# Transformer layer with rotary attention, shared expert and routed experts

A Trainium2 kernel in raw Bass, and a series of changes to it. Each change is traced through the code, then its result is given.

The kernel runs attention, a norm with routing, the shared expert with dispatch, the routed experts and a final combine as phases, each with one instruction stream per engine ordered by semaphores. The shared expert works on pairs of row tiles: `shared.up` and `shared.down` run on the tensor queue, the hidden activations are split into high and low parts, and `shared.add` on the vector queue adds the result into `m.acc`. `D` is 256 and `HC` is 8; `TILES` is 32, the only multiple of 16 above 20 for which every wait on `shared.added` in `combine` follows the add it waits for. Ten early pairs run in `shared_and_dispatch`, and `combine` runs the other six, from tile 20 on. In `combine` the vector queue reads tile i of `m.acc` in slot i, adds the two gathered expert rows, and feeds the final normalisation, whose buffers are rings of eight.

## The inputs

The reference program's inputs, by name, type and shape:

~~~text
L0_attn_x: float32 [8, 512, 256]
L0_attn_Wqkv: float32 [256, 768]
L0_attn_Wo: float32 [256, 256]
L0_ffn_norm_weight: float32 [256]
L0_ffn_router_w: float32 [8, 256]
L0_ffn_sw1: float32 [256, 1024]
L0_ffn_sb1: float32 [1024]
L0_ffn_sw2: float32 [1024, 256]
L0_ffn_sb2: float32 [256]
L0_ffn_ew1: float32 [8, 256, 1024]
L0_ffn_eb1: float32 [8, 1024]
L0_ffn_ew2: float32 [8, 1024, 256]
L0_ffn_eb2: float32 [8, 256]
~~~

## The kernel

This version passes the check below. Parts that the changes do not touch are left out, as marked.

~~~python
from contextlib import ExitStack
import concourse.bass as bass
from concourse import mybir
import numpy as np
F32 = mybir.dt.float32
F32R = mybir.dt.float32r
BF16 = mybir.dt.bfloat16
U32 = mybir.dt.uint32
I32 = mybir.dt.int32
ALU = mybir.AluOpType
ACT = mybir.ActivationFunctionType
AX_X = mybir.AxisListType.X
P = 128
class Steps:
    def __init__(self, nc, ctx, tag):
        self.nc, self.ctx, self.tag = nc, ctx, tag
    def sb(self, name, shape, dt):
        return self.ctx.enter_context(self.nc.sbuf_tensor(f"{self.tag}_{name}", shape, dt))
    def ps(self, name, shape, dt):
        return self.ctx.enter_context(self.nc.psum_tensor(f"{self.tag}_{name}", shape, dt))
    def sem(self, name):
        return self.ctx.enter_context(self.nc.semaphore(f"{self.tag}_{name}"))
def attention(nc, xT, Wqkv, rope_cos, rope_sin, attn_out, slots_x):
    D, T = xT.shape
    DH, L = rope_cos.shape[2], P * rope_cos.shape[1]
    H = D // DH
    B = T // L
    NT = L // P
    DC = D // P
    G = 4
    HG = H // G
    U = G * NT
    NG = B * HG
    TERMS = 6
    KR = TERMS * DH
    SCALE = float(DH) ** -0.5
    A_LEAD = U + 4
    BODY = 2 * HG
    FIRST = 1
    PASSES = (NG - FIRST - 1) // BODY
    HEAD, TAIL = FIRST, FIRST + PASSES * BODY
    QK_LEAD, V_LEAD = 6, 4
    T_LEAD = A_LEAD + 8
    PROJECT_QK, ROPE, COPY_OUT, TURN_OUT, NORM_OUT = (1, 2), (2, 3, 4), 4, 7, (9, 10)
    PROJECT_V, COPY_V, SPLIT_MAX, TURN_MAX, COPY_MAX = 11, 12, 12, (13, 15), (14, U)
    PIECE_1, PIECE_2, SPREAD, SPLIT_X = 7, 11, 0, 12
    ADD_PV = 2
    RING = 4
    PR = 8
    assert NT == HG and NG % BODY == 0 and U == 16
    Q_PIECES, K_PIECES = (1, 1, 1, 2, 2, 3), (1, 2, 3, 1, 2, 1)
    assert len(Q_PIECES) == len(K_PIECES) == TERMS
    with ExitStack() as ctx:
        a = Steps(nc, ctx, "att")
        w = a.sb("w", [P, DC, 3 * D], F32)
        cos = a.sb("cos", [P, NT, DH], F32)
        sin = a.sb("sin", [P, NT, DH], F32)
        xt = a.sb("xt", [P, 2, DC, L], F32)
        wh = a.sb("wh", [P, DC, 3 * D], F32R)
        wl = a.sb("wl", [P, DC, 3 * D], F32R)
        xh = a.sb("xh", [P, 2, DC, L], F32R)
        xl = a.sb("xl", [P, 2, DC, L], F32R)
        zero = a.sb("zero", [P, 2048], F32)
        ident = a.sb("ident", [P, P], BF16)
        identf = a.sb("identf", [P, P], F32)
        stack = a.sb("stack", [P, 2, NT, 2, H, KR], BF16)
        qk = a.sb("qk", [P, RING, G, 2, L], BF16)
        V = a.sb("V", [P, 2, NT, H, 32], F32)
        prob = a.sb("prob", [P, PR, L], F32)
        mx = a.sb("mx", [P, 2, U], F32)
        mrest = a.sb("mrest", [P, U], F32)
        mstk = a.sb("mstk", [P, U, 32], BF16)
        rc = a.sb("rc", [P, 2 * D], F32)
        rs = a.sb("rs", [P, 2 * D], F32)
        rr = a.sb("rr", [P, 2 * D], F32)
        r1 = a.sb("r1", [P, 2 * D], F32)
        oT = a.sb("oT", [P, L], F32)
        rden = a.sb("rden", [P, U], F32)
        ob = a.sb("ob", [P, 2, NT, D], F32)
        psA = [a.ps(f"psA{i}", [P, L], F32) for i in range(3)]
        A_BANK = [0, 1, 2] * 5 + [1]
        psB = [a.ps(f"psB{i}", [P, L], F32) for i in range(2)]
        psV = a.ps("psV", [P, L], F32)
        psT = a.ps("psT", [P, 2, L], BF16)
        psX = a.ps("psX", [P, 512], F32)
        psXt = psX[:, :].bitcast(BF16)
        s_w = a.sem("w_loaded")
        s_x = [a.sem(f"x_loaded{i}") for i in range(2)]
        s_wh, s_wl = a.sem("w_hi"), a.sem("w_lo")
        s_xh, s_xl = a.sem("x_hi"), a.sem("x_lo")
        s_const = a.sem("constants")
        s_init = a.sem("init")
        s_zero = a.sem("slots_zeroed")
        s_amm = a.sem("score_rows")
        s_max = a.sem("row_max")
        s_bmm = a.sem("score_cols")
        s_exp = a.sem("probs")
        s_pv = a.sem("pv")
        s_oev = a.sem("o_copied")
        s_otr = a.sem("o_turned")
        s_onrm = a.sem("o_normed")
        s_ost = [a.sem(f"o_stored{i}") for i in range(2)]
        s_tmm = a.sem("head_turned")
        s_tev = a.sem("head_ready")
        s_msp = a.sem("max_split")
        s_mtr = a.sem("max_turned")
# ... lines 107 to 119 left out
        def at(it, v, per_group):
            return v if it is None else v + it * (per_group * BODY)
        def wait(eng, it, s, v, per_group):
            if it is None and v <= 0:
                return
            assert v > 0, (v, s)
            eng.wait_ge(s, at(it, v, per_group))
# ... lines 127 to 130 left out
                for p in range(HEAD, HEAD + BODY):
                    period(p, it)
            if after_loop is not None:
                after_loop()
            for p in range(TAIL, NG + 1):
                period(p, None)
        def valid(i, n):
            return 0 <= i < n
        def heads_of(t):
            return t[:, :].rearrange("p (h d) -> p h d", d=DH)
        def terms(stack, b, t):
            return stack[:, b % 2, t].rearrange("p i h (m d) -> p (i h) m d", d=DH)
        block = ctx.enter_context(nc.Block())
        @block.sync
        def _(sp):
            x_seq = xT.rearrange("(c p) (b l) -> b p c l", p=P, l=L)
            out_seq = attn_out.rearrange("(b t p) d -> b p t d", t=NT, p=P)
            sp.dma_start(w[:, :, :], Wqkv.rearrange("(c p) n -> p c n", p=P)).then_inc(s_w, 16)
            sp.wait_ge(s_w, 16)
            sp.dma_start(xt[:, 0, :, :], x_seq[0]).then_inc(s_x[0], 16)
            sp.dma_start(cos[:, :, :], rope_cos).then_inc(s_w, 16)
            sp.dma_start(sin[:, :, :], rope_sin).then_inc(s_w, 16)
            sp.dma_start(xt[:, 1, :, :], x_seq[1]).then_inc(s_x[1], 16)
            with sp.Fori(0, B // 2 - 1) as i:
                for k in range(2):
                    sp.wait_ge(s_xl, k + 1 + i * 2)
                    sp.dma_start(xt[:, k, :, :], x_seq[bass.ds(2 + k + i * 2, 1)].rearrange("o p c l -> p (o c) l")).then_inc(s_x[k], 16)
                    sp.wait_ge(s_onrm, HG * (k + 1) + i * (2 * HG))
                    sp.dma_start(out_seq[bass.ds(k + i * 2, 1)].rearrange("o p t d -> p (o t) d"), ob[:, k, :, :]).then_inc(s_ost[k], 16)
            for k in range(2):
                sp.wait_ge(s_onrm, HG * (B - 1 + k))
                sp.dma_start(out_seq[B - 2 + k], ob[:, k, :, :]).then_inc(s_ost[k], 16)
            for k in range(2):
                sp.wait_ge(s_ost[k], 16 * (B // 2))
        @block.gpsimd
        def _(pool):
            for k, step in enumerate((
                lambda: pool.memset(ident[:, :], 0.0),
                lambda: pool.affine_select(out=ident[:, :], in_=ident[:, :], compare_op=ALU.not_equal, fill=1.0,
                                           base=0, pattern=[[-1, P]], channel_multiplier=1),
                lambda: pool.memset(identf[:, :], 0.0),
                lambda: pool.affine_select(out=identf[:, :], in_=identf[:, :], compare_op=ALU.not_equal, fill=1.0,
                                           base=0, pattern=[[-1, P]], channel_multiplier=1),
                lambda: pool.memset(zero[:, :], 0.0),
            )):
                step().then_inc(s_init, 1)
                pool.wait_ge(s_init, k + 1)
            rows = slots_x.shape[0] // P
            slots = slots_x.rearrange("(p r) d -> p (r d)", p=P)
            n = 0
            for c in range(0, rows * D, 2048):
                pool.dma_start(slots[:, c:c + 2048], zero[:, :]).then_inc(s_zero, 16)
                n += 16
            def x_lo(b, it):
                v = b + 1
                pool.wait_ge(s_xh, v if it is None else v + it * 2)
                pool.tensor_tensor(xl[:, b % 2], xt[:, b % 2], xh[:, b % 2].bitcast(F32), ALU.subtract).then_inc(s_xl, 1)
            def period(p, it):
# ... lines 189 to 193 left out
                wait(pool, it, s_qrd, tile + 1, 1)
                pool.tensor_tensor(rr[:, :], rc[:, :], rs[:, :], ALU.add).then_inc(s_rr, 1)
                wait(pool, it, s_p1, tile + 1, 1)
                pool.tensor_tensor(heads_of(r1), heads_of(rr), st[:, :, 0, :], ALU.subtract).then_inc(s_r1, 1)
# ... lines 198 to 206 left out
            groups(pool, period)
            pool.wait_ge(s_zero, n)
        @block.tensor
        def _(pe):
            pe.wait_ge(s_init, 4)
            pe.wait_ge(s_const, 1)
            pe.wait_ge(s_wl, 1)
# ... lines 214 to 240 left out
            def take_psX(p, use, it):
# ... lines 242 to 246 left out
                for s, n, most in ((s_qrd, p + QK_LEAD + (use > QK), NG), (s_onrm, p - 1 + (use > OUT), NG),
                                   (s_vev, p + V_LEAD + (use > VALUE), NG), (s_mev, 2 * p + 2 + (use > MAX0), 2 * NG)):
                    wait(pe, it, s, min(n, most), 1)
            def turn_max(g, half, it):
                take_psX(g - 1, (MAX0, MAX1)[half], it)
# ... lines 252 to 274 left out
            def project(tile, c, it, value):
                b, t = tile // NT, tile % NT
                if c == 0:
                    take_psX(tile - (V_LEAD if value else QK_LEAD), VALUE if value else QK, it)
                    if t == 0 and not value:
                        pe.wait_ge(s_xl, b + 1 if it is None else b + 1 + it * 2)
                o, cols = (psX[:, 0:D], slice(2 * D, 3 * D)) if value else (psX[:, :], slice(0, 2 * D))
                rows = slice(t * P, (t + 1) * P)
# ... lines 283 to 285 left out
                if c == DC - 1:
                    m.then_inc(s_vmm if value else s_qmm, 1)
            def period(p, it):
                for u in range(U):
# ... lines 290 to 310 left out
        def _(act):
# ... lines 312 to 337 left out
            def x_hi(b, it):
                v = 16 * (b // 2 + 1)
                act.wait_ge(s_x[b % 2], v if it is None else v + it * 16)
                wait(act, it, s_vmm, NT * (b - 1), 1)
                act.activation(xh[:, b % 2], xt[:, b % 2], ACT.Copy).then_inc(s_xh, 1)
            act.wait_ge(s_w, 16)
            act.activation(wh[:, :, :], w[:, :, :], ACT.Copy).then_inc(s_wh, 1)
            x_hi(0, None)
# ... lines 346 to 363 left out
        def _(dve):
            LINKS = 4
            done = [0]
            def link(ins):
                ins.then_inc(s_dve, 1)
                done[0] += 1
# ... lines 370 to 412 left out
            def rope(tile, k, it):
# ... lines 414 to 423 left out
                else:
                    dve.tensor_tensor(heads_of(rs)[:, :, half:], x[:, :, 0:half], table(sin, half, DH), ALU.mult).then_inc(s_qrd, 1)
            def piece_1(tile, it):
                b, t = tile // NT, tile % NT
# ... lines 428 to 440 left out
            dve.memset(qk[96:99, :, :, 1, :], 1.0).then_inc(s_const, 1)
            dve.wait_ge(s_w, 48)
            def period(p, it):
                for u in range(U):
# ... lines 445 to 465 left out
EARLY_BLOCKS = 10
def norm_and_route(nc, x, attn, Wo, norm_w, router_wT, sw1, sb1c, sw2, sb2, rows, m):
    T, D = x.shape
    DC, NT = D // P, 4
    E = router_wT.shape[1]
    NB = T // (NT * P)
    TILES = NB * NT
    SWP = DC * sw1.shape[1] // 512
    SPLIT_FROM = 6
    with ExitStack() as ctx:
# ... lines 476 to 518 left out
        def _(sp):
            sp.dma_start(wo[:, :, :], Wo.rearrange("(c p) n -> p c n", p=P)).then_inc(s_w, 16)
            sp.dma_start(rw[:, :, :], router_wT.rearrange("(c p) e -> p c e", p=P)).then_inc(s_w, 16)
            sp.dma_start(nw[:, :], norm_w.partition_broadcast(P)).then_inc(s_w, 16)
            a_blk = attn.rearrange("(b t p) d -> b p t d", t=NT, p=P)
            x_blk = x.rearrange("(b t p) d -> b p t d", t=NT, p=P)
            for b in range(NB):
                if b >= 2:
                    sp.wait_ge(s_y, NT * (b - 1))
                sp.dma_start(at[:, b % 2], a_blk[b]).then_inc(s_in[b % 2], 16)
                sp.dma_start(xr[:, b % 2], x_blk[b]).then_inc(s_in[b % 2], 16)
                if b == 1:
                    for w, src in ((sw[0], sw1), (sw[1], sw2)):
                        n = src.shape[1]
                        sp.dma_start(w[:, :, :].rearrange("p a b -> p (a b)").rearrange("p (c n) -> p c n", n=n),
                                     src.rearrange("(c p) n -> p c n", p=P)).then_inc(s_sw, 16)
                    sp.dma_start(m.sb1[:, :], sb1c).then_inc(s_sw, 16)
                    sp.dma_start(m.sb2[:, :], sb2.partition_broadcast(P)).then_inc(s_sw, 16)
        @block.gpsimd
        def _(pool):
            for k, step in enumerate((
                lambda: pool.memset(ident[:, :], 0.0),
                lambda: pool.affine_select(out=ident[:, :], in_=ident[:, :], compare_op=ALU.not_equal, fill=1.0,
                                           base=0, pattern=[[-1, P]], channel_multiplier=1),
                lambda: pool.memset(eps[:, 0:1], 1e-5),
                lambda: pool.memset(eps[:, 1:2], 1e-8),
            )):
                step().then_inc(s_id, 1)
                pool.wait_ge(s_id, k + 1)
            pool.wait_ge(s_w, 48)
            pool.wait_ge(s_sw, 64)
            for i in range(TILES):
                pool.wait_ge(s_x1, i + 1)
                pool.tensor_tensor(rows[:, i, :], m.acc[:, i, :], nw[:, :], ALU.mult).then_inc(s_xw, 1)
                if SPLIT_FROM - 5 <= i < SPLIT_FROM - 5 + 4 * SWP and (i - SPLIT_FROM + 5) % 2 == 0:
                    q = (i - SPLIT_FROM + 5) // 2
                    pool.wait_ge(s_swh, q + 1)
                    pool.tensor_tensor(m.sw_lo[q // SWP][:, q % SWP, :], sw[q // SWP][:, q % SWP, :],
                                       m.sw_hi[q // SWP][:, q % SWP, :].bitcast(F32), ALU.subtract).then_inc(s_swl, 1)
            pool.wait_ge(s_xw, TILES)
            pool.wait_ge(s_swl, 2 * SWP)
        SLOTS = TILES + 8
# ... lines 561 to 563 left out
        def _(pe):
            pe.wait_ge(s_id, 2)
            pe.wait_ge(s_w, 48)
            for slot in range(SLOTS):
                turn, proj, norm, route = stages(slot, (0, 1, 6, 7))
# ... lines 569 to 642 left out
        def _(dve):
            done = [0]
            def link(ins):
                ins.then_inc(s_dve, 1)
                done[0] += 1
                dve.wait_ge(s_dve, done[0])
            dve.wait_ge(s_w, 48)
            for slot in range(SLOTS):
                proj, dev, rms = stages(slot, (1, 3, 4))
                if dev is not None:
                    i = dev
                    dve.wait_ge(s_sd, i + 1)
                    link(dve.reciprocal(sd[:, i % 4, 1:2], sd[:, i % 4, 0:1]))
                    dve.tensor_scalar(m.acc[:, i, :], y[:, i % 4, :], mv[:, i % 4, 0:1], sd[:, i % 4, 1:2],
                                      ALU.subtract, ALU.mult).then_inc(s_x1, 1)
                    dve.scalar_tensor_tensor(ms[:, i % 4, :], mv[:, i % 4, 1:2], sd[:, i % 4, 1:2], sd[:, i % 4, 1:2],
                                             ALU.mult, ALU.mult).then_inc(s_ms, 1)
                if rms is not None:
                    i = rms
                    dve.wait_ge(s_rms, i + 1)
                    dve.reciprocal(sd[:, i % 4, 3:4], sd[:, i % 4, 2:3]).then_inc(s_irms, 1)
                if proj is not None:
                    i = proj
                    b, t = i // NT, i % NT
                    if t == 0:
                        dve.wait_ge(s_in[b % 2], 32 * (b // 2 + 1))
                    dve.wait_ge(s_prj, i + 1)
                    dve.tensor_tensor(y[:, i % 4, :], psP[i % 2][:, 0:D], xr[:, b % 2, t, :], ALU.add).then_inc(s_y, 1)
                    dve.wait_ge(s_y, i + 1)
                    link(dve.bn_stats(st[:, i % 4, :], y[:, i % 4, :]))
                    dve.bn_aggr(mv[:, i % 4, :], st[:, i % 4, :]).then_inc(s_var, 1)
# ... lines 674 to 684 left out
    def wait(self, eng, s, per, off):
        v = per * self.k + off
        if self.it is None:
            if v > 0:
                eng.wait_ge(s, v)
        else:
            assert v + 2 * per > 0
            eng.wait_ge(s, v + self.it * (2 * per))
class Shared:
    def __init__(self, a, m, first, buffers=1):
        self.m, self.first, self.buffers = m, first, buffers
        self.DC, self.D = m.rowsT.shape[1], m.acc.shape[2]
# ... lines 697 to 718 left out
    def rows_lo(self, dve, n):
        n.wait(dve, self.rows_hi_ready, 1, 1)
        dve.tensor_tensor(self.xl[:, n.parity], self.rows_of(n), self.xh[:, n.parity].bitcast(F32),
                          ALU.subtract).then_inc(self.rows_lo_ready, 1)
    def up(self, pe, n, first=0, last=None):
        hi, lo, x = self.m.sw1_hi, self.m.sw1_lo, n.parity
        n.wait(pe, self.rows_lo_ready, 1, 1)
# ... lines 726 to 739 left out
    def hidden_lo(self, eng, n, h):
        n.wait(eng, self.hi_ready, self.HC, h + 1)
        hh, hl = self.hidden_of(n)
        eng.tensor_tensor(hl[:, h, :], self.h32[:, h % 4, :], hh[:, h, :].bitcast(F32),
                          ALU.subtract).then_inc(self.lo_ready, 1)
    def down(self, pe, n, part=0, parts=1):
        hi, lo = self.m.sw2_hi, self.m.sw2_lo
        hh, hl = self.hidden_of(n)
        steps = 2 * self.HC // parts
        if part == 0:
            n.wait(pe, self.added, 1, -1)
        for step in range(part * steps, (part + 1) * steps):
            r, h = divmod(step, self.HC)
# ... lines 753 to 758 left out
        if part == parts - 1:
            ins.then_inc(self.down_done, 1)
    def add(self, dve, n):
        n.wait(dve, self.down_done, 1, 1)
        acc = self.m.acc[:, bass.ds(n.n * 2 + self.first, 2), :]
        dve.tensor_tensor(acc, self.psD[n.parity][:, :, :], acc, ALU.add).then_inc(self.added, 1)
def shared_and_dispatch(nc, tri, marks, slots_x, rows, m):
    TILES, E = m.logits.shape[1], m.logits.shape[2]
    NB = m.early_blocks
    RANK_AFTER = 1
    POOLED = 2
    LT = m.list_tile
    NL = m.tile_expert.shape[1]
    MOST = TILES * P // LT
    with ExitStack() as ctx:
# ... lines 774 to 811 left out
        def _(sp):
            sp.dma_start(mk[:, :], marks).then_inc(s_k, 16)
            sp.dma_start(trs[:, :], tri).then_inc(s_k, 16)
# ... lines 815 to 823 left out
        def _(pe):
            def do(n):
                shared.up(pe, n)
                if n.is_number(RANK_AFTER):
                    pe.wait_ge(s_both, 1)
                    pe.wait_ge(s_k, 32)
                    flat = both[:, :, :].rearrange("p t e -> p (t e)")
                    pe.matmul(psR[:, 0:TILES * E], trs[:, :], flat, start=True, stop=True)
                    pe.matmul(psC[:, 0:TILES * E], ones[:, :], flat, start=True, stop=True).then_inc(s_rank, 1)
                shared.down(pe, n)
            run(pe, do)
        @block.scalar
        def _(act):
            def do(n):
                for h in range(shared.HC):
                    shared.relu(act, n, h)
                    if h == 3 and not n.is_number(NB - 1):
                        shared.rows_hi(act, n.next())
            act.activation(prb[:, :, :], m.logits[:, :, :], ACT.Sigmoid).then_inc(s_sig, 1)
            shared.rows_hi(act, Nth(0))
            run(act, do)
        @block.vector
        def _(dve):
            done = [0]
            def link(ins):
                ins.then_inc(s_dve, 1)
                done[0] += 1
                dve.wait_ge(s_dve, done[0])
            def over_experts(v):
                return v.unsqueeze(2).to_broadcast([P, TILES, E])
            def over_tiles(v):
                return v.unsqueeze(1).to_broadcast([P, TILES, E])
            def pick(k):
                link(dve.reduce_max(top[:, k, :], prb[:, :, :], AX_X))
# ... lines 858 to 861 left out
            def choose():
# ... lines 863 to 866 left out
                link(dve.scalar_tensor_tensor(prb[:, :, :].rearrange("p t e -> p (t e)"), oh[:, 0, :, :].rearrange("p t e -> p (t e)"),
                                              -2.0, prb[:, :, :].rearrange("p t e -> p (t e)"), ALU.mult, ALU.add))
                pick(1)
                dve.tensor_tensor(both[:, :, :], oh[:, 0, :, :], oh[:, 1, :, :], ALU.add).then_inc(s_both, 1)
                link(dve.tensor_tensor(den[:, :], top[:, 0, :], top[:, 1, :], ALU.add))
                link(dve.tensor_scalar(den[:, :], den[:, :], 1e-6, None, ALU.add))
                link(dve.reciprocal(den[:, :], den[:, :]))
                link(dve.tensor_tensor(m.gate[:, :, :], top[:, :, :], den[:, :].unsqueeze(1).to_broadcast([P, 2, TILES]), ALU.mult))
            def place():
                dve.wait_ge(s_rank, 1)
                link(dve.tensor_copy(tot[:, :, :], psC[:, 0:TILES * E].rearrange("p (t e) -> p e t", e=E)))
                for e in range(E):
                    link(dve.tensor_tensor_scan(cum[:, e, :], first, tot[:, e, :], 0.0, ALU.mult, ALU.add))
                link(dve.tensor_tensor(over[:, :, :], cum[:, :, TILES - 1:TILES].to_broadcast([P, E, MOST]),
                                       thr.unsqueeze(1).to_broadcast([P, E, MOST]), ALU.is_gt))
                link(dve.reduce_sum(nb[:, :], over[:, :, :], AX_X))
                link(dve.tensor_tensor_scan(cb[:, :], first[:, 0:E], nb[:, :], 0.0, ALU.mult, ALU.add))
                link(dve.tensor_tensor(base[:, :], cb[:, :], nb[:, :], ALU.subtract))
                link(dve.tensor_scalar(base[:, :], base[:, :], float(LT), None, ALU.mult))
                link(dve.tensor_tensor(cum[:, :, :], cum[:, :, :], tot[:, :, :], ALU.subtract))
                link(dve.tensor_tensor(pos[:, :, :], psR[:, 0:TILES * E].rearrange("p (t e) -> p t e", e=E),
                                       cum[:, :, :].rearrange("p e t -> p t e"), ALU.add))
                link(dve.tensor_tensor(pos[:, :, :], pos[:, :, :], over_tiles(base[:, :]), ALU.add))
                for k in range(2):
                    link(dve.tensor_tensor(key[:, :, :], pos[:, :, :], oh[:, k, :, :], ALU.mult))
                    link(dve.reduce_sum(spot[:, k, :], key[:, :, :], AX_X))
                dve.tensor_copy(m.slot[:, :, :], spot[:, :, :]).then_inc(s_slot, 1)
                link(dve.tensor_tensor(past[:, :, :], idx.unsqueeze(2).to_broadcast([P, NL, E]),
                                       cb[:, :].unsqueeze(1).to_broadcast([P, NL, E]), ALU.is_ge))
                link(dve.reduce_sum(tef[:, :], past[:, :, :], AX_X))
                link(dve.tensor_scalar(tef[:, :], tef[:, :], float(E - 1), None, ALU.min))
                link(dve.tensor_copy(m.tile_expert[:, :], tef[:, :]))
            def add_bias(part):
                some = m.acc[:, part * TILES // 16:(part + 1) * TILES // 16, :]
                link(dve.tensor_tensor(some, some, m.sb2[:, :].unsqueeze(1).to_broadcast([P, TILES // 16, m.sb2.shape[1]]), ALU.add))
            def do(n, also=None):
                for h in range(shared.HC):
                    shared.hidden_lo(dve, n, h)
                    if also:
                        also(h)
                    if h == 4 and not n.is_number(NB - 1):
                        shared.rows_lo(dve, n.next())
                    if h == 4:
                        shared.add(dve, n.before())
            shared.rows_lo(dve, Nth(0))
            choose()
            shared.rows_lo(dve, Nth(1))
            shared.rows_lo(dve, Nth(2))
            shared.add(dve, Nth(0))
            place()
            with dve.Fori(1, NB // 2 - 1) as it:
                for k in range(2):
                    do(Nth(k, it))
            for n in range(NB - 2, NB):
                do(Nth(n), lambda h, n=n: add_bias((n - NB + 2) * 8 + h))
            shared.add(dve, Nth(NB - 1))
        @block.gpsimd
        def _(pool):
            for n in range(POOLED):
                for h in range(shared.HC):
                    shared.hidden_lo(pool, Nth(n), h)
            pool.wait_ge(s_slot, 1)
            for i in range(TILES):
                for k in range(2):
                    pool.indirect_dma_start(slots_x, bass.IndirectOffsetOnAxis(ap=m.slot[:, k, i:i + 1], axis=0),
                                            rows[:, i, :], None).then_inc(s_sc, 16)
            pool.wait_ge(s_sc, 16 * 2 * TILES)
def experts(nc, slots_x, ew1, eb1c, ew2, eb2, slots_y, m):
    E, D, HID = ew1.shape
    DC, HC = D // P, HID // P
    LT = m.list_tile
    NL = m.tile_expert.shape[1]
    RT = LT // P
    WP = 4
    HP = HC // WP
    assert NL % 2 == 0 and RT * D == 512 and RT == 2
    with ExitStack() as ctx:
# ... lines 944 to 970 left out
        s_w2h, s_w2l = a.sem("w2_hi"), a.sem("w2_lo")
        s_up = a.sem("up")
        s_rel = a.sem("relu")
        s_hh, s_hl = a.sem("hidden_hi"), a.sem("hidden_lo")
        s_dn = a.sem("down")
        s_y = a.sem("outputs")
        s_st = [a.sem(f"stored{i}") for i in range(2)]
        x_tile = slots_x.rearrange("(n r p) d -> n p r d", r=RT, p=P)
        y_tile = slots_y.rearrange("(n r p) d -> n p r d", r=RT, p=P)
        def w1_piece(t, q):
# ... lines 981 to 983 left out
        class Tile:
            def __init__(self, k, it, base=0):
                self.k, self.it, self.base = k, it, base
                self.j = k + 2 * base if it is None else k + 2 * base + it * 2
                self.first = it is None and base == 0
            def wait(self, eng, s, per_tile, off):
                v = per_tile * (self.k + 2 * self.base) + off
                if self.it is None:
                    if v > 0:
                        eng.wait_ge(s, v)
                else:
                    assert v + 2 * per_tile > 0
                    eng.wait_ge(s, v + self.it * (2 * per_tile))
# ... lines 997 to 1020 left out
        def _(sp):
            def tile(t):
                k, j = t.k, t.j
                e = sp.value_load(m.tile_expert[0:1, bass.ds(j, 1)], min_val=0, max_val=E - 1)
                t.wait(sp, s_tr, 1, -1)
                sp.dma_start(xs[:, k], x_tile[bass.ds(j, 1)].rearrange("o p r d -> p (o r) d")).then_inc(s_x[k], 16)
                t.wait(sp, s_w1l, WP, -WP)
                sp.dma_start(w1[:, k], ew1[bass.ds(e, 1)].rearrange("o (c p) h -> p (o c) h", p=P)).then_inc(s_w1[k], 16)
                t.wait(sp, s_rel, HC, -HC)
                sp.dma_start(b1[:, k, :], eb1c[bass.ds(e, 1)].rearrange("o p h -> p (o h)")).then_inc(s_w1[k], 16)
                t.wait(sp, s_w2l, WP, -WP)
                sp.dma_start(w2[:, k], ew2[bass.ds(e, 1)].rearrange("o (c p) d -> p (o c) d", p=P)).then_inc(s_w2[k], 16)
                t.wait(sp, s_y, RT, -RT)
                sp.dma_start(b2[:, k, :], eb2[bass.ds(e, 1), :].to_broadcast([P, D])).then_inc(s_w2[k], 16)
            run(sp, tile, False)
        @block.gpsimd
        def _(pool):
            pool.memset(ident[:, :], 0.0).then_inc(s_id, 1)
            pool.wait_ge(s_id, 1)
            pool.affine_select(out=ident[:, :], in_=ident[:, :], compare_op=ALU.not_equal, fill=1.0,
                               base=0, pattern=[[-1, P]], channel_multiplier=1).then_inc(s_id, 1)
            def store(k, j):
                pool.dma_start(y_tile[bass.ds(j, 1)].rearrange("o p r d -> p (o r) d"), ys[:, k]).then_inc(s_st[k], 16)
            def tile(t):
                for q in range(WP):
                    t.wait(pool, s_w2h, WP, q + 1)
                    pool.tensor_tensor(w2_piece(w2l, q), w2_piece(w2[:, t.k], q), w2_piece(w2h, q).bitcast(F32),
                                       ALU.subtract).then_inc(s_w2l, 1)
                t.wait(pool, s_y, RT, RT)
                store(t.k, t.j)
            run(pool, tile, False)
            for k in range(2):
                pool.wait_ge(s_st[k], 16 * (NL // 2))
# ... lines 1054 to 1093 left out
        def _(act):
            def rows_hi(t):
                t.wait(act, s_tr, 1, 1)
                t.wait(act, s_up, HC, -HC)
                act.activation(xh[:, t.k], psT[:, :].rearrange("p (c r) -> p c r", c=DC), ACT.Copy).then_inc(s_xh, 1)
            def w1_hi(t, q):
                if q == 0:
                    t.wait_pair(act, s_w1, 32, 32)
                t.wait(act, s_up, HC, (q + 1) * HP - HC)
                act.activation(w1_piece(w1h, q), w1_piece(w1[:, t.k], q), ACT.Copy).then_inc(s_w1h, 1)
            def w2_hi(t, q):
                if q == 0:
                    t.wait_pair(act, s_w2, 32, 32)
                    t.wait(act, s_dn, RT, 0)
                act.activation(w2_piece(w2h, q), w2_piece(w2[:, t.k], q), ACT.Copy).then_inc(s_w2h, 1)
            def relu(t, h):
                t.wait(act, s_up, HC, h + 1)
                t.wait(act, s_hl, HC, h - 3)
                act.activation(h32[:, h % 4, :], psU[h % 4][:, 0:LT], ACT.Relu, bias=b1[:, t.k, h:h + 1]).then_inc(s_rel, 1)
            def tile(t):
                for h in range(HC):
                    relu(t, h)
                    if h % 2 == 0:
                        w2_hi(t, h // 2)
                if not is_last(t):
                    rows_hi(after(t))
                    for q in range(WP):
                        w1_hi(after(t), q)
            rows_hi(Tile(0, None))
            for q in range(WP):
                w1_hi(Tile(0, None), q)
            run(act, tile, True)
        @block.vector
        def _(dve):
            def rows_lo(t):
                t.wait(dve, s_xh, 1, 1)
                dve.tensor_tensor(xl[:, t.k], psT[:, :].rearrange("p (c r) -> p c r", c=DC), xh[:, t.k].bitcast(F32),
                                  ALU.subtract).then_inc(s_xl, 1)
            def w1_lo(t, q):
                t.wait(dve, s_w1h, WP, q + 1)
                dve.tensor_tensor(w1_piece(w1l, q), w1_piece(w1[:, t.k], q), w1_piece(w1h, q).bitcast(F32),
                                  ALU.subtract).then_inc(s_w1l, 1)
            def split_hidden(t, h):
                t.wait(dve, s_rel, HC, h + 1)
                dve.tensor_copy(hh[:, h, :], h32[:, h % 4, :]).then_inc(s_hh, 1)
            def split_hidden_lo(t, h):
                t.wait(dve, s_hh, HC, h + 1)
                dve.tensor_tensor(hl[:, h, :], h32[:, h % 4, :], hh[:, h, :].bitcast(F32), ALU.subtract).then_inc(s_hl, 1)
            def output(t, r):
                if r == 0:
                    t.wait_pair(dve, s_w2, 32, 32)
                    t.wait_pair(dve, s_st, 16, 0)
                t.wait(dve, s_dn, RT, r + 1)
                dve.tensor_tensor(ys[:, t.k, r, :], psD[r][:, 0:D], b2[:, t.k, :], ALU.add).then_inc(s_y, 1)
            def tile(t):
                for h in range(HC):
                    split_hidden(t, h)
                    split_hidden_lo(t, h)
                if not is_last(t):
                    rows_lo(after(t))
                    w1_lo(after(t), 0)
                    w1_lo(after(t), 1)
                output(t, 0)
                if not is_last(t):
                    w1_lo(after(t), 2)
                    w1_lo(after(t), 3)
                output(t, 1)
            rows_lo(Tile(0, None))
            for q in range(WP):
                w1_lo(Tile(0, None), q)
            run(dve, tile, True)
def combine(nc, slots_y, out, m):
    T, D = out.shape
    TILES = T // P
    R, RG = 8, 8
    NB = TILES // 2 - m.early_blocks
    with ExitStack() as ctx:
        a = Steps(nc, ctx, "out")
        g = a.sb("g", [P, RG, 2, D], F32)
        y = a.sb("y", [P, R, D], F32)
        o = a.sb("o", [P, R, D], F32)
        st = a.sb("st", [P, R, 6], F32)
        mv = a.sb("mv", [P, R, 2], F32)
        sd = a.sb("sd", [P, R, 3], F32)
        shared = Shared(a, m, 2 * m.early_blocks, buffers=2)
        eps = a.sb("eps", [P, 1], F32)
        s_g = [a.sem(f"gathered{i}") for i in range(RG)]
        s_eps = a.sem("eps_set")
        s_var = a.sem("variance")
        s_sd = a.sem("deviation")
        s_nm = a.sem("mean_scaled")
        s_o = a.sem("normed")
        s_y = a.sem("summed")
        s_st = [a.sem(f"stored{i}") for i in range(R)]
        s_dve = a.sem("vector_chain")
        block = ctx.enter_context(nc.Block())
        @block.gpsimd
        def _(pool):
            for i in range(TILES):
                if i >= RG:
                    pool.wait_ge(s_y, i - RG + 1)
                for k in range(2):
                    pool.indirect_dma_start(g[:, i % RG, k, :], None, slots_y,
                                            bass.IndirectOffsetOnAxis(ap=m.slot[:, k, i:i + 1], axis=0)).then_inc(s_g[i % RG], 16)
        @block.vector
        def _(dve):
            done = [0]
            def link(ins):
                ins.then_inc(s_dve, 1)
                done[0] += 1
                dve.wait_ge(s_dve, done[0])
            dve.memset(eps[:, :], 1e-5).then_inc(s_eps, 1)
            shared.rows_lo(dve, Nth(0))
            for slot in range(TILES + 2):
                if slot < TILES:
                    i, r = slot, slot % R
                    dve.wait_ge(s_g[i % RG], 32 * (i // RG + 1))
                    if i >= R:
                        dve.wait_ge(s_o, i - R + 1)
                    if i >= shared.first:
                        Nth((i - shared.first) // 2).wait(dve, shared.added, 1, 1)
                    link(dve.scalar_tensor_tensor(y[:, r, :], g[:, i % RG, 0, :], m.gate[:, 0, i:i + 1], m.acc[:, i, :], ALU.mult, ALU.add))
                    dve.scalar_tensor_tensor(y[:, r, :], g[:, i % RG, 1, :], m.gate[:, 1, i:i + 1], y[:, r, :], ALU.mult, ALU.add).then_inc(s_y, 1)
                    dve.wait_ge(s_y, i + 1)
                    link(dve.bn_stats(st[:, r, :], y[:, r, :]))
                    dve.bn_aggr(mv[:, r, :], st[:, r, :]).then_inc(s_var, 1)
                if slot >= 2:
                    j = slot - 2
                    r = j % R
                    dve.wait_ge(s_sd, j + 1)
                    link(dve.reciprocal(sd[:, r, 1:2], sd[:, r, 0:1]))
                    dve.scalar_tensor_tensor(sd[:, r, 2:3], mv[:, r, 0:1], -1.0, sd[:, r, 1:2], ALU.mult, ALU.mult).then_inc(s_nm, 1)
                n, h = divmod(2 * (slot - 1), shared.HC)
                if 0 <= n < NB:
                    shared.hidden_lo(dve, Nth(n), h)
                    shared.hidden_lo(dve, Nth(n), h + 1)
                if h == 2 and 0 <= n and n + 1 < NB:
                    shared.rows_lo(dve, Nth(n + 1))
                if h == 0 and 2 <= n <= NB + 1:
                    shared.add(dve, Nth(n - 2))
        @block.tensor
        def _(pe):
            for n in range(NB + 1):
                for part in range(4):
                    if n < NB:
                        shared.up(pe, Nth(n), 2 * part, 2 * part + 2)
                    if n >= 1:
                        shared.down(pe, Nth(n - 1), part, 4)
        @block.scalar
        def _(act):
            shared.rows_hi(act, Nth(0))
            act.wait_ge(s_eps, 1)
            for slot in range(TILES + 3):
                n, h = divmod(2 * slot, shared.HC)
                if n < NB:
                    shared.relu(act, Nth(n), h)
                    shared.relu(act, Nth(n), h + 1)
                if h == 2 and n + 1 < NB:
                    shared.rows_hi(act, Nth(n + 1))
                if 1 <= slot <= TILES:
                    i = slot - 1
                    act.wait_ge(s_var, i + 1)
                    act.activation(sd[:, i % R, 0:1], mv[:, i % R, 1:2], ACT.Sqrt, bias=eps[:, 0:1]).then_inc(s_sd, 1)
                if slot >= 3:
                    j = slot - 3
                    r = j % R
                    act.wait_ge(s_nm, j + 1)
                    if j >= R:
                        act.wait_ge(s_st[r], 16 * (j // R))
                    act.activation(o[:, r, :], y[:, r, :], ACT.Identity, bias=sd[:, r, 2:3], scale=sd[:, r, 1:2]).then_inc(s_o, 1)
        @block.sync
        def _(sp):
            for i in range(TILES):
                sp.wait_ge(s_o, i + 1)
                sp.dma_start(out[i * P:(i + 1) * P, :], o[:, i % R, :]).then_inc(s_st[i % R], 16)
            for r in range(R):
                sp.wait_ge(s_st[r], 16 * (TILES // R))
class Carried:
    def __init__(self, nc, ctx, T, D, E, HID, list_tile):
# ... lines 1273 to 1275 left out
        lists = 2 * T // list_tile + E
        self.early_blocks = EARLY_BLOCKS
        self.acc = a.sb("acc", [P, n, D], F32)
        self.rowsT = a.sb("rowsT", [P, D // P, T], F32)
        self.sw_hi = [a.sb(f"sw{i + 1}_hi", [P, D // P * HID // 512, 512], F32R) for i in range(2)]
        self.sw_lo = [a.sb(f"sw{i + 1}_lo", [P, D // P * HID // 512, 512], F32R) for i in range(2)]
        for i, cols in enumerate((HID, D)):
            for part, t in (("hi", self.sw_hi[i]), ("lo", self.sw_lo[i])):
                v = t[:, :, :].rearrange("p a b -> p (a b)").rearrange("p (c n) -> p c n", n=cols)
                if i == 0 and part == "hi":
                    self.sw1_hi = v
                elif i == 0:
                    self.sw1_lo = v
                elif part == "hi":
                    self.sw2_hi = v
                else:
                    self.sw2_lo = v
        self.sb1 = a.sb("sb1", [P, HID // P], F32)
        self.sb2 = a.sb("sb2", [P, D], F32)
        self.logits = a.sb("logits", [P, n, E], F32)
        self.gate = a.sb("gate", [P, 2, n], F32)
        self.slot = a.sb("slot", [P, 2, n], U32)
        self.tile_expert = a.sb("tile_expert", [P, lists], I32)
def layer(nc, x, xT, Wqkv, rope_cos, rope_sin, Wo, norm_w, router_wT, sw1, sb1c, sw2, sb2,
          ew1, eb1c, ew2, eb2, tri, marks, out):
    T, D = x.shape
    E = ew1.shape[0]
    LT = 256
    slots = 2 * T + E * LT
    attn = nc.dram_tensor("attn_rows", (T, D), F32, kind="Internal").ap()
    slots_x = nc.dram_tensor("slots_x", (slots, D), F32, kind="Internal").ap()
    slots_y = nc.dram_tensor("slots_y", (slots, D), F32, kind="Internal").ap()
    attention(nc, xT, Wqkv, rope_cos, rope_sin, attn, slots_x)
    with ExitStack() as ctx:
        m = Carried(nc, ctx, T, D, E, sw1.shape[1], LT)
        with nc.sbuf_tensor("all_rows", [P, T // P, D], F32) as rows:
# ... lines 1312 to 1315 left out
def kernel(L0_attn_x, L0_attn_Wqkv, L0_attn_Wo, L0_ffn_norm_weight, L0_ffn_router_w, L0_ffn_sw1, L0_ffn_sb1,
# ... lines 1317 to 1320 left out
    B, L, D = x.shape
    T = B * L
    x2 = np.ascontiguousarray(x.reshape(T, D))
    E, _, HID = L0_ffn_ew1.shape
    DH, LT = 16, 256
# ... lines 1326 to 1358 left out
    args = [nc.dram_tensor(n, v.shape, mybir.dt.from_np(v.dtype), kind="ExternalInput").ap() for n, v in arrays.items()]
    out = nc.dram_tensor("out", (T, D), F32, kind="ExternalOutput").ap()
# ... lines 1361 to 1364 left out
~~~

## The check

Each version is built for the chip and then run in the instruction-level simulator with its race detector on. The run must end, and the outputs must be finite and agree with the reference within bounds. A version can fail by a data race (a PSUM bank conflict among them), a semaphore race, a deadlock, NaN or inf, wrong values, a read of memory that it has not written, or a refusal by the build. The simulator fills memory that was never written with NaN and refuses most reads of bytes that still belong to an earlier tile.

## Change 1, to the kernel above

~~~diff
--- before.py
+++ after.py
@@ -1210,8 +1210,6 @@
                     dve.wait_ge(s_g[i % RG], 32 * (i // RG + 1))
                     if i >= R:
                         dve.wait_ge(s_o, i - R + 1)
-                    if i >= shared.first:
-                        Nth((i - shared.first) // 2).wait(dve, shared.added, 1, 1)
                     link(dve.scalar_tensor_tensor(y[:, r, :], g[:, i % RG, 0, :], m.gate[:, 0, i:i + 1], m.acc[:, i, :], ALU.mult, ALU.add))
                     dve.scalar_tensor_tensor(y[:, r, :], g[:, i % RG, 1, :], m.gate[:, 1, i:i + 1], y[:, r, :], ALU.mult, ALU.add).then_inc(s_y, 1)
                     dve.wait_ge(s_y, i + 1)
~~~

The change removes, in `combine`, the vector queue's wait on `shared.added` before it reads `m.acc` for tiles from `shared.first` on. Two things are to be checked: whether every pair's `shared.add` is issued in an earlier slot than the reads of its tiles, and whether the waits left between them ensure that its write of `m.acc` has finished before the first `scalar_tensor_tensor` reads it.

`divmod(2 * (slot - 1), shared.HC)` with `HC` 8 gives a block four slots, and `if h == 0 and 2 <= n <= NB + 1` issues the add of pair m in slot 4m + 9. `NB` is 6 and `shared.first` is 20, so pair m is first read in slot 20 + 2m. Pair 0 has slot 9 against 20, pair 4 has 25 against 28, pair 5 has 29 against 30. Every add is issued in an earlier slot.

For pairs 0 to 4 whole slots lie between, and their `link` waits count instructions queued behind the add. For pair 5 the add is the last vector instruction of slot 29, and nothing waits on its increment of `added`. Slot 30 opens with waits on `s_g[6]` and `s_o`, which rest on work up to tile 22. The queue's last wait on itself is the `link` of `reciprocal` in slot 29, two instructions ahead of the add.

The next vector instruction reads tile 30, which the add writes. The Vector page says issue order does not make such a read safe, so the two accesses race.

Verdict: it fails with a data race.

Result: the version failed with a data race.

~~~text
RaceCondition: Single-core race (core 0)
READ(all_acc) without proper synchronization with prior op WRITE(all_acc) which is DVE instruction #2457, but this READ is only synchronized with DVE instructions through #2455.
Prior Instruction I-11662 : DVE TensorTensor wait:S[out_down]>=6 out=[dt.float32@all_acc_set+7680:[[8192, 128], [1, 512]]] in=[dt.float32@out_psD1_set:[[512, 128], [1, 512]], dt.float32@all_acc_set+7680:[[8192, 128], [1, 512]]] op=AluOpType.add  update:S[out_added]++1
[cut]
~~~

## Change 2, to the kernel above

~~~diff
--- before.py
+++ after.py
@@ -897,8 +897,8 @@
                 link(dve.tensor_scalar(tef[:, :], tef[:, :], float(E - 1), None, ALU.min))
                 link(dve.tensor_copy(m.tile_expert[:, :], tef[:, :]))
             def add_bias(part):
-                some = m.acc[:, part * TILES // 16:(part + 1) * TILES // 16, :]
-                link(dve.tensor_tensor(some, some, m.sb2[:, :].unsqueeze(1).to_broadcast([P, TILES // 16, m.sb2.shape[1]]), ALU.add))
+                some = m.acc[:, part * TILES // 8:(part + 1) * TILES // 8, :]
+                link(dve.tensor_tensor(some, some, m.sb2[:, :].unsqueeze(1).to_broadcast([P, TILES // 8, m.sb2.shape[1]]), ALU.add))
             def do(n, also=None):
                 for h in range(shared.HC):
                     shared.hidden_lo(dve, n, h)
@@ -918,7 +918,7 @@
                 for k in range(2):
                     do(Nth(k, it))
             for n in range(NB - 2, NB):
-                do(Nth(n), lambda h, n=n: add_bias((n - NB + 2) * 8 + h))
+                do(Nth(n), lambda h, n=n: add_bias((n - NB + 2) * 4 + h // 2) if h % 2 == 1 else None)
             shared.add(dve, Nth(NB - 1))
         @block.gpsimd
         def _(pool):
~~~

The change makes each `add_bias` call cover twice as many tiles of `m.acc` and issues the calls only at odd `h` in the last two blocks. Two things are to be checked: whether the parts together cover every tile of `m.acc` exactly once, and whether each `add_bias` and any `shared.add` on the same tiles are ordered by a wait so that neither update is lost.

`TILES // 8` is 4, so part p covers tiles 4p to 4p + 3. In blocks 8 and 9 the lambda acts at h = 1, 3, 5 and 7, where `(n - NB + 2) * 4 + h // 2` gives parts 0 to 3 and then 4 to 7. The eight parts cover tiles 0 to 31 once each, and the broadcast of `m.sb2` has the same four tiles.

Each `add_bias` goes through `link`, so it has finished before the next vector instruction. The early pairs are tiles 0 to 19. The add of pair 6, in block 7, waited for `down` of block 6, which had waited for `added` to reach 5. Pairs 0 to 4 are therefore done before part 0 touches tiles 0 to 3.

Part 0's own `link` then covers all earlier adds, the queue being strict FIFO. Pair 7, tiles 14 and 15, is added at h = 4 of block 8; the linked part 2 at h = 5 separates it from part 3. Part 4, tiles 16 to 19, finishes before the adds of pairs 8 and 9 are issued. No update is lost.

Verdict: it passes the check.

Result: the version passed the check.

## Change 3, on top of change 2

~~~diff
--- before.py
+++ after.py
@@ -1210,8 +1210,6 @@
                     dve.wait_ge(s_g[i % RG], 32 * (i // RG + 1))
                     if i >= R:
                         dve.wait_ge(s_o, i - R + 1)
-                    if i >= shared.first:
-                        Nth((i - shared.first) // 2).wait(dve, shared.added, 1, 1)
                     link(dve.scalar_tensor_tensor(y[:, r, :], g[:, i % RG, 0, :], m.gate[:, 0, i:i + 1], m.acc[:, i, :], ALU.mult, ALU.add))
                     dve.scalar_tensor_tensor(y[:, r, :], g[:, i % RG, 1, :], m.gate[:, 1, i:i + 1], y[:, r, :], ALU.mult, ALU.add).then_inc(s_y, 1)
                     dve.wait_ge(s_y, i + 1)
~~~

The change removes from `combine` the wait on `shared.added` that stood before the vector queue's reads of the later `m.acc` tiles. Two things are to be checked: whether the last pair's `shared.add` has completed its write of `m.acc` when the first `scalar_tensor_tensor` reads that pair, and whether for each earlier pair some remaining wait separates the add from the read.

`NB` is 6, so the last pair is number 5, tiles 30 and 31. `if h == 0 and 2 <= n <= NB + 1` reaches its add with n = 7, in slot 29, as that slot's final vector instruction. `add` ends with `.then_inc(self.added, 1)`, and after the removal no vector wait reads that count. Slot 30 begins with `s_g[6]`, counting gathers released by `s_y` of tile 22, and `s_o`, which ScalarE raised for tile 22. Neither depends on the add. The newest wait on the vector queue's own work is the `link` around `reciprocal` in slot 29, and the add comes two instructions later. `scalar_tensor_tensor` then reads tile 30 directly behind the add that writes it. The Vector page says that adjacent instructions on this engine need a semaphore for a read after write.

For pair m up to 4 the add is in slot 4m + 9 and the read in slot 20 + 2m, so pair 4 still has slots 26 and 27 between, with `link` waits on instructions behind the add. Those pairs are ordered; pair 5 is not, and its read of `m.acc` races with the add.

Verdict: it fails with a data race.

Result: the version failed with a data race.

~~~text
RaceCondition: Single-core race (core 0)
READ(all_acc) without proper synchronization with prior op WRITE(all_acc) which is DVE instruction #2449, but this READ is only synchronized with DVE instructions through #2447.
Prior Instruction I-11646 : DVE TensorTensor wait:S[out_down]>=6 out=[dt.float32@all_acc_set+7680:[[8192, 128], [1, 512]]] in=[dt.float32@out_psD1_set:[[512, 128], [1, 512]], dt.float32@all_acc_set+7680:[[8192, 128], [1, 512]]] op=AluOpType.add  update:S[out_added]++1
[cut]
~~~
